# A change to a kernel

A Trainium2 kernel in raw Bass. Each change is traced through the code before it is run; then its result is given, and at the end why.

## The inputs

The reference program's inputs, by name, type and shape:

~~~text
L0_attn_x: float32 [8, 512, 128]
L0_attn_Wq: float32 [128, 1024]
L0_attn_Wk: float32 [128, 1024]
L0_attn_Wv: float32 [128, 1024]
L0_attn_Wo: float32 [1024, 128]
L0_attn_rel_emb: float32 [32, 16]
L0_ffn_gate_w: float32 [2, 128]
L0_ffn_w1: float32 [2, 128, 512]
L0_ffn_b1: float32 [2, 512]
L0_ffn_w2: float32 [2, 512, 128]
L0_ffn_b2: float32 [2, 128]
L0_ffn_sw1: float32 [128, 512]
L0_ffn_sb1: float32 [512]
L0_ffn_sw2: float32 [512, 128]
L0_ffn_sb2: float32 [128]
L0_c: float32 [8, 128]
L0_wmod: float32 [128, 768]
~~~

## The kernel

This version passes the check below. Parts that the changes do not touch are left out, as marked.

~~~python
from contextlib import ExitStack
import numpy as np
import concourse.bass as bass
from concourse import mybir
F32 = mybir.dt.float32
F16 = mybir.dt.float16
BF16 = mybir.dt.bfloat16
ALU = mybir.AluOpType
ACT = mybir.ActivationFunctionType
AXX = mybir.AxisListType.X
P = 128
B, S, D = 8, 512, 128
H, DK = 16, 64
TPB = S // P
TILES = B * TPB
PAIRS = H // 2
ITERS = B * PAIRS
RING = 3
UNROLL = 6
LOOPS = (ITERS - 4) // UNROLL
HID, EXPERTS = 512, 3
HC = HID // P
CHUNKS = EXPERTS * HC
EPS = 1e-5
BUCKETS, EXACT = 32, 8
FAR = 91
BAND = 2 * FAR + P - 2
OFFS = 2 * (FAR + P - 2) + 1
M_ROW = DK
M_SCALE = 32.0
FAR_ROW = M_ROW + 1
WQ, WK, WV, WO = 0, 1024, 2048, 3072
W1 = 4096
W2 = W1 + EXPERTS * HID
WCOLS = W2 + EXPERTS * HC * D
POOL_LO = (3,)
DVE_LO = (0, 1, 2)
def band_of(kt):
    first = P * kt - FAR + 1
    q0, q1 = max(0, first), min(S, first + BAND)
    return q0, q1, q0 - first
def bucket_of(n):
    a = abs(n)
    b = a if a < EXACT else EXACT + sum(a * a >= 64 * 2 ** j for j in range(1, EXACT))
    return b + (BUCKETS // 2 if n < 0 else 0)
def shape_constants():
# ... lines 47 to 55 left out
    for j in range(TPB):
        for side in range(2):
            for part in range(2):
# ... lines 59 to 61 left out
                rowmask[r, 3 + j] = 1
                indicator[r] = (q <= P * j - FAR) if side == 0 else (q >= P * j + P - 1 + FAR)
    return {"ident": np.eye(P, dtype=np.float32), "onehot": onehot, "select": select,
            "rowmask": rowmask, "indicator": indicator}
def adaln_program(nc, ins, consts, out):
    x_d = ins["L0_attn_x"].rearrange("b s d -> (b s) d").rearrange("(t p) d -> p t d", p=P)
    out_d = out.rearrange("b s d -> (b s) d").rearrange("(t p) d -> p t d", p=P)
    bias_scratch = nc.dram_tensor("bias_scratch", (P, H, OFFS), F32, kind="Internal").ap()
    ctx = ExitStack()
    with ctx:
        ctx.enter_context(nc.allow_non_contiguous_dma(reason="small transposed vectors"))
        def sb(name, shape, dt=F32):
            return ctx.enter_context(nc.sbuf_tensor(name, shape, dt))
        def sem(name):
            return ctx.enter_context(nc.semaphore(name))
        bank = [ctx.enter_context(nc.psum_tensor(f"bank{i}", [P, 512], F32)) for i in range(8)]
# ... lines 78 to 87 left out
        pair_lo = sb("pair_lo", [P, 2 * S], F16)
        q_hilo = sb("q_hilo", [P, RING * 2 * S], F16)
        q_ext = sb("q_ext", [P, RING * 2 * S], F16)
        k_hihi = sb("k_hihi", [P, RING * 2 * S], F16)
        VP = DK + 2
        v_hi = sb("v_hi", [P, RING * 2 * TPB * VP], F16)
        v_lo = sb("v_lo", [P, RING * 2 * TPB * DK], F16)
        probs = sb("probs", [P, 2 * TPB * S])
        probs_lo = sb("probs_lo", [P, 2 * TPB * S], F16)
# ... lines 97 to 99 left out
        ctx_n = sb("ctx_n", [P, TPB * P])
# ... lines 101 to 139 left out
        def mod_col(i, b):
            return mod[:, bass.ds(i * B + b, 1)]
# ... lines 142 to 150 left out
        far_rows = sem("far_rows")
        ln = [{k: sem(f"ln{ph}_{k}") for k in ("stats", "aggr", "eps", "rstd", "xn", "xT", "h32", "hi", "lo")}
              for ph in range(2)]
        (proj_done, scores_done, tops_done, top_done, topT_done, mrow_done, qkv_hi, qkv_lo, exp_done, band_done,
         lo_dve, lo_pool, pv_done, recip_done, norm_done, ctxT_done, ctx_out, ctx_lo, wo_done, wout_read,
         summed) = map(sem, ("proj_done", "scores_done", "tops_done", "top_done", "topT_done", "mrow_done", "qkv_hi",
                             "qkv_lo", "exp_done", "band_done", "lo_dve", "lo_pool", "pv_done", "recip_done",
                             "norm_done", "ctxT_done", "ctx_out", "ctx_lo", "wo_done", "wout_read", "summed"))
        attn_back, resid = sem("attn_back"), sem("resid")
        (gate_done, masked, up_done, hid_done, hid_lo_done, down_done, moe_done, moe_back, y_done) = map(
# ... lines 161 to 163 left out
        def st_bank(kt):
            return bank[kt % 2]
        def s_bank(t):
            return bank[2 + t % 2]
        PV, PROJ, TURN, WOUT = bank[4], bank[5], bank[6], bank[7]
        def slot(ring, hh):
            return (2 * ring + hh) * S
        def attention(eng, iteration):
            iteration(0, 0)
            iteration(1, 1)
            with eng.Fori(0, LOOPS) as j:
                for u in range(UNROLL):
                    iteration(UNROLL * j + 2 + u, 2 + u)
            iteration(ITERS - 2, ITERS - 2)
            iteration(ITERS - 1, ITERS - 1)
        def is_at(it, n):
            return isinstance(it, int) and it == n
        w_pieces = [
            (WQ, 1024, ins["L0_attn_Wq"]), (WK, 1024, ins["L0_attn_Wk"]), (WV, 1024, ins["L0_attn_Wv"]),
            (WO, 1024, ins["L0_attn_Wo"].rearrange("(g p) n -> p g n", p=P)),
            (W1, 1024, ins["L0_ffn_w1"].rearrange("e d h -> d e h")),
# ... lines 185 to 188 left out
        ATTN_PIECES = 4
        def w_part(t, o, n):
            if o in (WQ, WK):
                return t[:, o:o + n].rearrange("p (g d h) -> p g h d", h=2, d=DK)
            return t[:, o:o + n]
        def w_source(o, n):
            if o in (WQ, WK):
                return w_raw[:, o:o + n].rearrange("p (g h d) -> p g h d", h=2, d=DK)
            return w_raw[:, o:o + n]
        def w_view(o, n, src):
            t = w_raw[:, o:o + n]
            return t if len(src.shape) == 2 else t.rearrange("p (g n) -> p g n", n=src.shape[-1])
        @block.sync
        def _(sp):
# ... lines 203 to 213 left out
            sp.dma_start(exp_bias[:, :].rearrange("p (h c) -> p h c", h=H), toeplitz).then_inc(bias_in, 16)
            def max_row_in(n, ring, hh):
                sp.wait_ge(mrow_done, 2 * n + hh + 1)
                o = slot(ring, hh)
                sp.dma_start(q_ext[M_ROW:M_ROW + 1, o:o + S].rearrange("o (t c) -> o t c", c=P),
                             max_row[:, hh * P:hh * P + P]).then_inc(mrow_in[hh], 16)
            def spread(dst, src, done):
                sp.dma_start(dst.rearrange("p (h c) -> p h c", h=2), src).then_inc(done, 16)
            def spread_q(n, ring):
                o = slot(ring, 0)
                sp.wait_ge(qkv_hi, 3 * n + 1)
                spread(q_hilo[0:DK, o:o + 2 * S], pair_hi[:, 0:S], spread_a)
                spread(q_ext[0:DK, o:o + 2 * S], pair_hi[:, 0:S], spread_b)
                sp.wait_ge(qkv_lo, 3 * n + 1)
                spread(q_hilo[DK:P, o:o + 2 * S], pair_lo[:, 0:S], spread_a)
            def spread_k(n, ring):
                o = slot(ring, 0)
                sp.wait_ge(qkv_hi, 3 * n + 2)
                spread(k_hihi[0:DK, o:o + 2 * S], pair_hi[:, S:2 * S], spread_a)
                spread(k_hihi[DK:P, o:o + 2 * S], pair_hi[:, S:2 * S], spread_a)
                sp.wait_ge(qkv_lo, 3 * n + 2)
                at = (((n + PAIRS) << 1) & (2 * PAIRS - 2)) << 9
                spread(k_lo[0:DK, bass.ds(at, 2 * S)], pair_lo[:, S:2 * S], spread_b)
            def iteration(it, i):
                if not is_at(it, ITERS - 2) and not is_at(it, ITERS - 1):
                    spread_q(it + 2, (i + 2) % RING)
                max_row_in(it, i % RING, 1)
                if not is_at(it, ITERS - 2) and not is_at(it, ITERS - 1):
                    spread_k(it + 2, (i + 2) % RING)
                if not is_at(it, ITERS - 1):
                    max_row_in(it + 1, (i + 1) % RING, 0)
            sp.wait_ge(far_in, 16 * 2 * RING)
            spread_q(0, 0)
            spread_k(0, 0)
            max_row_in(0, 0, 0)
            spread_q(1, 1)
            spread_k(1, 1)
            attention(sp, iteration)
            with sp.Fori(0, B // 2) as j:
                for par in range(2):
# ... lines 254 to 260 left out
        def _(pool):
# ... lines 262 to 278 left out
            def layernorm(ph):
                s = ln[ph]
                pool.wait_ge(s["eps"], 1)
                pool.tensor_tensor(rstd[:, :], var_eps[:, :], minus_half[:, :], ALU.pow).then_inc(s["rstd"], 1)
                with pool.Fori(0, B // 2) as j:
                    for par in range(2):
                        b = 2 * j + par
                        pool.wait_ge(s["hi"], b + 1)
                        pool.tensor_tensor(hT_lo[:, bass.ds(b * S, S)], h32[:, par * S:par * S + S],
                                           hT_hi[:, bass.ds(b * S, S)], ALU.subtract).then_inc(s["lo"], 1)
            pool.wait_ge(fills, 1)
            layernorm(0)
            pool.wait_ge(w_lo_done, len(w_pieces))
            pool.memset(attn_T, 0.0).then_inc(summed, 1)
            pool.wait_ge(bias_in, 16)
            def numerators(n, hh, kts):
                g2 = ((n & (PAIRS - 1)) * 2 + hh) * BAND
                for kt in kts:
                    q0, q1, c0 = band_of(kt)
                    o = (hh * TPB + kt) * S
                    pool.wait_ge(exp_done, 8 * n + 4 * hh + kt + 1)
                    at = ((g2 << kt) >> kt) + c0
                    pool.tensor_tensor(probs[:, o + q0:o + q1], probs[:, o + q0:o + q1],
                                       exp_bias[:, bass.ds(at, q1 - q0)], ALU.mult).then_inc(band_done, 1)
                    if kt in POOL_LO:
                        pool.wait_ge(band_done, 8 * n + 4 * hh + kt + 1)
                        pool.tensor_tensor(probs_lo[:, o:o + S], probs[:, o:o + S],
                                           probs[:, o:o + S].bitcast(BF16)[:, 1:2 * S:2],
                                           ALU.subtract).then_inc(lo_pool, 1)
            def context_lo(n):
                pool.wait_ge(ctx_out, n + 1)
                pool.tensor_tensor(ctxT_lo[:, :], ctxT[:, :], ctxT[:, :].bitcast(BF16)[:, 1:2 * S:2],
                                   ALU.subtract).then_inc(ctx_lo, 1)
            def add_pairs(m):
                y = attn_T[:, bass.ds(((m >> 2) & (B - 1)) * S, S)]
                pool.wait_ge(wout_read, m + 2)
                pool.wait_ge(summed, m + 1)
                pool.tensor_tensor(y, y, attn_part[:, :], ALU.add).then_inc(summed, 1)
            def iteration(it, i):
                numerators(it, 0, range(TPB))
                if i % 2 == 1 and not is_at(it, 1):
                    add_pairs(it // 2 - 1 if isinstance(it, int) else (it >> 1) - 1)
                numerators(it, 1, (0, 1))
                if not is_at(it, 0):
                    context_lo(it - 1)
                numerators(it, 1, (2, 3))
            attention(pool, iteration)
            context_lo(ITERS - 1)
            add_pairs(ITERS // 2 - 1)
            layernorm(1)
        @block.scalar
        def _(act):
            act.dma_start(ident[:, :], consts["ident"]).then_inc(consts_in, 16)
            act.dma_start(onehot[:, :], consts["onehot"]).then_inc(consts_in, 16)
            act.dma_start(select[:, :], consts["select"]).then_inc(consts_in, 16)
            act.dma_start(rowmask[:, :], consts["rowmask"]).then_inc(consts_in, 16)
            for s in range(2 * RING):
                act.dma_start(q_ext[DK:P, s * S:s * S + S], consts["indicator"][DK:P, :]).then_inc(far_in, 16)
            act.wait_ge(small_in, 16 * 9)
            act.activation(cT[:, B:2 * B], cT[:, 0:B], ACT.Exp, scale=-1.0).then_inc(setup_act, 1)
# ... lines 339 to 343 left out
            def layernorm(ph):
                s = ln[ph]
                shift, scale = (0, 1) if ph == 0 else (3, 4)
                with act.Fori(0, B // 2) as j:
                    for par in range(2):
                        b = 2 * j + par
                        act.wait_ge(s["xT"], b + 1)
                        act.wait_ge(s["lo"], 2 * j)
                        act.activation(h32[:, par * S:par * S + S], bank[par][:, :], ACT.Identity,
                                       bias=mod_col(shift, b), scale=mod_col(scale, b)).then_inc(s["h32"], 1)
                        act.wait_ge(s["h32"], b + 1)
                        act.activation(hT_hi[:, bass.ds(b * S, S)], h32[:, par * S:par * S + S],
                                       ACT.Copy).then_inc(s["hi"], 1)
# ... lines 357 to 365 left out
            act.activation(k_lo[DK:P, :].rearrange("p (a c) -> p a c", c=P),
                           far_tile[DK:P, :].unsqueeze(2).to_broadcast([DK, H * TPB, P]),
                           ACT.Copy).then_inc(far_rows, 1)
            def exponentials(n, hh, kts):
                for kt in kts:
                    if kt == 0 and not (isinstance(n, int) and n == 0):
                        act.wait_ge(pv_done, 2 * n - 1 + hh)
                    o = (hh * TPB + kt) * S
                    act.wait_ge(scores_done, 8 * n + 4 * hh + kt + 1)
                    act.activation(probs[:, o:o + S], st_bank(kt)[:, :], ACT.Exp).then_inc(exp_done, 1)
            def pair_hi_part(n, k):
                act.wait_ge(proj_done, 3 * n + k + 1)
                if not (isinstance(n, int) and n == 0):
                    act.wait_ge(spread_a, 64 * n)
                    act.wait_ge(spread_b, 32 * n)
                act.activation(pair_hi[:, k * S:k * S + S], PROJ[:, :], ACT.Copy).then_inc(qkv_hi, 1)
            def v_hi_part(n, ring):
                act.wait_ge(proj_done, 3 * n + 3)
                o = ring * 2 * TPB * VP
                act.activation(v_hi[:, o:o + 2 * TPB * VP].rearrange("p (a c) -> p a c", c=VP)[:, :, 0:DK],
                               PROJ[:, :].rearrange("p (a c) -> p a c", c=DK), ACT.Copy).then_inc(qkv_hi, 1)
            def max_row_out(n, hh):
                act.wait_ge(topT_done, 2 * n + hh + 1)
                if not (isinstance(n, int) and n == 0):
                    act.wait_ge(mrow_in[hh], 16 * n)
                act.activation(max_row[:, hh * P:hh * P + P], TURN[0:TPB, 0:P], ACT.Copy,
                               scale=-1.0 / M_SCALE).then_inc(mrow_done, 1)
            def context_out(n):
                act.wait_ge(ctxT_done, n + 1)
                act.activation(ctxT[:, :], TURN[:, :], ACT.Copy).then_inc(ctx_out, 1)
            def attn_part_out(m):
                act.wait_ge(wo_done, 2 * m + 2)
                act.wait_ge(summed, m + 1)
                act.activation(attn_part[:, :], WOUT[:, :], ACT.Copy,
                               scale=gates[:, bass.ds((m >> 2) & (B - 1), 1)]).then_inc(wout_read, 1)
            def iteration(it, i):
                project, rate = not is_at(it, ITERS - 2) and not is_at(it, ITERS - 1), not is_at(it, ITERS - 1)
                if project:
                    pair_hi_part(it + 2, 0)
                max_row_out(it, 1)
                exponentials(it, 0, (0, 1, 2, 3))
                if i % 2 == 1 and not is_at(it, 1):
                    attn_part_out(it // 2 - 1 if isinstance(it, int) else (it >> 1) - 1)
                if project:
                    pair_hi_part(it + 2, 1)
                exponentials(it, 1, (0, 1))
                if not is_at(it, 0):
                    context_out(it - 1)
                exponentials(it, 1, (2, 3))
                if project:
                    v_hi_part(it + 2, (i + 2) % RING)
                if rate:
                    max_row_out(it + 1, 0)
            pair_hi_part(0, 0)
            pair_hi_part(0, 1)
            v_hi_part(0, 0)
            max_row_out(0, 0)
            pair_hi_part(1, 0)
            pair_hi_part(1, 1)
            v_hi_part(1, 1)
            attention(act, iteration)
            context_out(ITERS - 1)
            attn_part_out(ITERS // 2 - 1)
            layernorm(1)
            with act.Fori(0, B // 2) as j:
                for par in range(2):
                    b = 2 * j + par
                    for c in range(CHUNKS):
                        e = (2, 0, 1)[c // HC]
                        act.wait_ge(up_done, CHUNKS * b + c + 1)
                        if c >= 4:
                            act.wait_ge(down_done, CHUNKS * b + c - 3)
                        else:
                            act.wait_ge(down_done, CHUNKS * b)
                        act.activation(hid[:, (c % 4) * S:(c % 4) * S + S], bank[c % 2][:, :], ACT.Relu,
# ... lines 441 to 446 left out
        def _(dve):
# ... lines 448 to 475 left out
            def layernorm(ph):
                s = ln[ph]
                with dve.Fori(0, B // 2) as j:
                    for par in range(2):
                        b = 2 * j + par
                        xb = x[:, bass.ds(b * S, S)]
                        if ph == 1:
                            dve.wait_ge(attn_back, b + 1)
                            dve.tensor_tensor(xb, xb, bank[2 + par][:, :], ALU.add).then_inc(resid, 1)
                            dve.wait_ge(resid, b + 1)
                        for t in range(TPB):
                            dve.bn_stats(stats[:, bass.ds((b * TPB + t) * 6, 6)],
                                         x[:, bass.ds(b * S + t * P, P)]).then_inc(s["stats"], 1)
                dve.wait_ge(s["stats"], TILES)
                for n in range(TILES):
                    dve.bn_aggr(mean_var[:, 2 * n:2 * n + 2], stats[:, 6 * n:6 * n + 6]).then_inc(s["aggr"], 1)
                dve.wait_ge(s["aggr"], TILES)
                dve.tensor_scalar(var_eps[:, :], mean_var[:, 1:2 * TILES:2], EPS, None, ALU.add).then_inc(s["eps"], 1)
                dve.wait_ge(s["rstd"], 1)
                with dve.Fori(0, B // 2) as j:
                    for par in range(2):
                        b = 2 * j + par
                        dve.wait_ge(s["xT"], 2 * j)
                        for t in range(TPB):
                            n = b * TPB + t
                            dve.tensor_scalar(xn[:, par * S + t * P:par * S + t * P + P],
                                              x[:, bass.ds(b * S + t * P, P)], mean_var[:, bass.ds(2 * n, 1)],
                                              rstd[:, bass.ds(n, 1)], ALU.subtract, ALU.mult).then_inc(s["xn"], 1)
# ... lines 504 to 527 left out
            for e in range(2):
                sign = -1.0 if e == 0 else 1.0
                dve.tensor_scalar(ctx_n[:, e * P:e * P + P], ones[:, :], gateT[:, e:e + 1], sign, ALU.mult, ALU.mult)
            dve.drain()
# ... lines 532 to 539 left out
            for k, (o, n, _) in enumerate(w_pieces[ATTN_PIECES:]):
                dve.wait_ge(w_hi_done, ATTN_PIECES + k + 1)
                dve.tensor_tensor(w_part(w_lo, o, n), w_source(o, n), w_part(w_hi, o, n),
                                  ALU.subtract).then_inc(w_lo_done, 1)
            def top(n, hh, t):
                if t == 0 and not (isinstance(n, int) and n == 0):
                    dve.wait_ge(topT_done, 2 * n - 1 + hh)
                dve.wait_ge(tops_done, 8 * n + 4 * hh + t + 1)
                dve.reduce_max(row_max[:, hh * TPB + t:hh * TPB + t + 1], s_bank(t)[:, :], AXX).then_inc(top_done, 1)
            def lo(n, hh, kt):
                if kt in POOL_LO:
                    return
                o = (hh * TPB + kt) * S
                dve.wait_ge(band_done, 8 * n + 4 * hh + kt + 1)
                dve.tensor_tensor(probs_lo[:, o:o + S], probs[:, o:o + S],
                                  probs[:, o:o + S].bitcast(BF16)[:, 1:2 * S:2], ALU.subtract).then_inc(lo_dve, 1)
            def pair_lo_part(n, k):
                dve.wait_ge(qkv_hi, 3 * n + k + 1)
                dve.tensor_tensor(pair_lo[:, k * S:k * S + S], PROJ[:, :], pair_hi[:, k * S:k * S + S],
                                  ALU.subtract).then_inc(qkv_lo, 1)
            def v_lo_part(n, ring):
                dve.wait_ge(qkv_hi, 3 * n + 3)
                o, ol = ring * 2 * TPB * VP, ring * 2 * TPB * DK
                dve.tensor_tensor(v_lo[:, ol:ol + 2 * TPB * DK].rearrange("p (a c) -> p a c", c=DK),
                                  PROJ[:, :].rearrange("p (a c) -> p a c", c=DK),
                                  v_hi[:, o:o + 2 * TPB * VP].rearrange("p (a c) -> p a c", c=VP)[:, :, 0:DK],
                                  ALU.subtract).then_inc(qkv_lo, 1)
            def normalise(n, hh):
                pvv = PV[:, 0:TPB * (DK + 1)].rearrange("p (t c) -> p t c", c=DK + 1)
                dve.wait_ge(pv_done, 2 * n + hh + 1)
                dve.reciprocal(recip[:, :].unsqueeze(2), pvv[:, :, DK:DK + 1]).then_inc(recip_done, 1)
                dve.wait_ge(recip_done, 2 * n + hh + 1)
                dve.tensor_tensor(ctx_n[:, :].rearrange("p (t c) -> p t c", c=P)[:, :, hh * DK:hh * DK + DK],
                                  pvv[:, :, 0:DK], recip[:, :].unsqueeze(2).to_broadcast([P, TPB, DK]),
                                  ALU.mult).then_inc(norm_done, 1)
            def iteration(it, i):
                project, rate = not is_at(it, ITERS - 2) and not is_at(it, ITERS - 1), not is_at(it, ITERS - 1)
                if project:
                    pair_lo_part(it + 2, 0)
                if rate:
                    top(it + 1, 0, 0)
                    top(it + 1, 0, 1)
                lo(it, 0, 0)
                lo(it, 0, 1)
                if not is_at(it, 0):
                    normalise(it - 1, 1)
                lo(it, 0, 2)
                if project:
                    pair_lo_part(it + 2, 1)
                if rate:
                    top(it + 1, 0, 2)
                    top(it + 1, 0, 3)
                lo(it, 1, 0)
                if rate:
                    top(it + 1, 1, 0)
                lo(it, 1, 1)
                if rate:
                    top(it + 1, 1, 1)
                if project:
                    v_lo_part(it + 2, (i + 2) % RING)
                if rate:
                    top(it + 1, 1, 2)
                lo(it, 1, 2)
                normalise(it, 0)
                if rate:
                    top(it + 1, 1, 3)
            pair_lo_part(0, 0)
            pair_lo_part(0, 1)
            v_lo_part(0, 0)
            for hh in range(2):
                for t in range(TPB):
                    top(0, hh, t)
            pair_lo_part(1, 0)
            pair_lo_part(1, 1)
            v_lo_part(1, 1)
            attention(dve, iteration)
            normalise(ITERS - 1, 1)
            layernorm(1)
            with dve.Fori(0, B // 2) as j:
                for par in range(2):
                    b = 2 * j + par
                    dve.wait_ge(gate_done, b + 1)
                    for e in range(2):
                        for k, src in enumerate((hT_hi, hT_lo)):
                            o = (2 * e + k) * S
                            dve.scalar_tensor_tensor(xm[:, o:o + S], bank[3][:, :], 0.0,
                                                     src[:, bass.ds(b * S, S)],
                                                     ALU.is_gt if e == 1 else ALU.is_le,
                                                     ALU.mult).then_inc(masked, 1)
                    for c in range(CHUNKS):
# ... lines 630 to 639 left out
        def _(pe):
# ... lines 641 to 649 left out
            def layernorm(ph):
                s = ln[ph]
                with pe.Fori(0, B // 2) as j:
                    for par in range(2):
                        b = 2 * j + par
                        pe.wait_ge(s["h32"], 2 * j)
                        pe.wait_ge(s["xn"], TPB * b + TPB)
                        for t in range(TPB):
                            o = par * S + t * P
                            mm = pe.transpose(bank[par][:, t * P:t * P + P], xn[:, o:o + P], ident[:, :])
                        mm.then_inc(s["xT"], 1)
            layernorm(0)
            def q_or_k(n, w, count):
                b, g = (n >> 3) & (B - 1), n & (PAIRS - 1)
                if not (isinstance(n, int) and n == 0 and count == 0):
                    pe.wait_ge(qkv_lo, 3 * n + count)
                h_hi, h_lo = hT_hi[:, bass.ds(b * S, S)], hT_lo[:, bass.ds(b * S, S)]
                pe.matmul(PROJ[:, :], w_hi[:, bass.ds(w + g * P, P)], h_hi, start=True, stop=False)
                pe.matmul(PROJ[:, :], w_lo[:, bass.ds(w + g * P, P)], h_hi, start=False, stop=False)
                pe.matmul(PROJ[:, :], w_hi[:, bass.ds(w + g * P, P)], h_lo, start=False,
                          stop=True).then_inc(proj_done, 1)
            def v_proj(n):
                b, g = (n >> 3) & (B - 1), n & (PAIRS - 1)
                pe.wait_ge(qkv_lo, 3 * n + 2)
                wv_hi, wv_lo = w_hi[:, bass.ds(WV + g * P, P)], w_lo[:, bass.ds(WV + g * P, P)]
                for t in range(TPB):
                    o = PROJ[:, t * P:t * P + P]
                    h_hi, h_lo = hT_hi[:, bass.ds(b * S + t * P, P)], hT_lo[:, bass.ds(b * S + t * P, P)]
                    pe.matmul(o, h_hi, wv_hi, start=True, stop=False)
                    pe.matmul(o, h_hi, wv_lo, start=False, stop=False)
                    mm = pe.matmul(o, h_lo, wv_hi, start=False, stop=True)
                mm.then_inc(proj_done, 1)
            def rough_scores(n, ring, hh, t):
                idx = 8 * n + 4 * hh + t
                o = slot(ring, hh)
                if not (isinstance(n, int) and n == 0) or hh or t >= 2:
                    pe.wait_ge(top_done, idx - 1)
                if hh == 0 and t == 0:
                    pe.wait_ge(spread_a, 64 * n + 64)
                pe.matmul(s_bank(t)[:, :], q_hilo[:, o + t * P:o + t * P + P], k_hihi[:, o:o + S],
                          start=True, stop=True).then_inc(tops_done, 1)
            def scores(n, ring, hh, kt):
                idx = 8 * n + 4 * hh + kt
                o = slot(ring, hh)
                if not (isinstance(n, int) and n == 0) or hh or kt >= 2:
                    pe.wait_ge(exp_done, idx - 1)
                pe.matmul(st_bank(kt)[:, :], k_hihi[:, o + kt * P:o + kt * P + P], q_hilo[:, o:o + S],
                          start=True, stop=False)
                if kt == 0:
                    pe.wait_ge(mrow_in[hh], 16 * n + 16)
                    if hh == 0:
                        pe.wait_ge(spread_b, 32 * n + 32)
                pe.matmul(st_bank(kt)[:, :],
                          k_lo[:, bass.ds(((n & (PAIRS - 1)) * 2 + hh) * S + kt * P, P)],
                          q_ext[:, o:o + S], start=False, stop=True).then_inc(scores_done, 1)
            def turn_tops(n, hh):
                pe.wait_ge(top_done, 8 * n + 4 * hh + 4)
                if hh == 1:
                    pe.wait_ge(mrow_done, 2 * n + 1)
                elif not isinstance(n, int) or n > 1:
                    pe.wait_ge(ctx_out, n - 1)
                elif n == 1:
                    pe.wait_ge(mrow_done, 2)
                pe.transpose(TURN[0:TPB, 0:P], row_max[:, hh * TPB:hh * TPB + TPB], ident[:, :]).then_inc(topT_done, 1)
            def attend_waits(n, hh):
                pe.wait_ge(lo_dve, (2 * n + hh + 1) * len(DVE_LO))
                pe.wait_ge(lo_pool, (2 * n + hh + 1) * len(POOL_LO))
                pe.wait_ge(qkv_lo, 3 * n + 3)
                if not (isinstance(n, int) and n == 0 and hh == 0):
                    pe.wait_ge(norm_done, 2 * n + hh)
            def attend(n, ring, hh, tiles):
                if 0 in tiles:
                    attend_waits(n, hh)
                for t in tiles:
                    o = t * (DK + 1)
                    for kt in range(TPB):
                        a = (ring * TPB + kt) * 2 + hh
                        vh, vl = v_hi[:, a * VP:a * VP + DK + 1], v_lo[:, a * DK:a * DK + DK]
                        pcol = (hh * TPB + kt) * S + t * P
                        p_hi = probs[:, pcol:pcol + P].bitcast(BF16)[:, 1:2 * P:2]
                        pe.matmul(PV[:, o:o + DK + 1], p_hi, vh, start=kt == 0, stop=False)
                        pe.matmul(PV[:, o:o + DK], p_hi, vl, start=False, stop=False)
                        mm = pe.matmul(PV[:, o:o + DK + 1], probs_lo[:, pcol:pcol + P], vh, start=False,
                                       stop=kt == TPB - 1)
                if TPB - 1 in tiles:
                    mm.then_inc(pv_done, 1)
            def turn_context(n):
                pe.wait_ge(norm_done, 2 * n + 2)
                if not (isinstance(n, int) and n == ITERS - 1):
                    pe.wait_ge(mrow_done, 2 * n + 4)
                for t in range(TPB):
                    mm = pe.transpose(TURN[:, t * P:t * P + P], ctx_n[:, t * P:t * P + P], ident[:, :])
                mm.then_inc(ctxT_done, 1)
            def out_product(n, odd):
                g = n & (PAIRS - 1)
                c_hi = ctxT[:, :].bitcast(BF16)[:, 1:2 * S:2]
                pe.wait_ge(ctx_lo, n + 1)
                if not odd:
                    pe.wait_ge(wout_read, (n >> 1) + 1)
                pe.matmul(WOUT[:, :], w_hi[:, bass.ds(WO + g * P, P)], c_hi, start=not odd, stop=False)
                pe.matmul(WOUT[:, :], w_lo[:, bass.ds(WO + g * P, P)], c_hi, start=False, stop=False)
                pe.matmul(WOUT[:, :], w_hi[:, bass.ds(WO + g * P, P)], ctxT_lo[:, :], start=False,
                          stop=odd).then_inc(wo_done, 1)
            def iteration(it, i):
                ring, nxt, nring = i % RING, it + 1, (i + 1) % RING
                after, last = not is_at(it, 0), is_at(it, ITERS - 1)
                project, rate = not last and not is_at(it, ITERS - 2), not last
                if project:
                    q_or_k(it + 2, WQ, 0)
                turn_tops(it, 1)
                if rate:
                    rough_scores(nxt, nring, 0, 0)
                    rough_scores(nxt, nring, 0, 1)
                scores(it, ring, 0, 0)
                scores(it, ring, 0, 1)
                scores(it, ring, 0, 2)
                scores(it, ring, 0, 3)
                if after:
                    attend(it - 1, (i - 1) % RING, 1, (0, 1, 2, 3))
                if project:
                    q_or_k(it + 2, WK, 1)
                scores(it, ring, 1, 0)
                if rate:
                    rough_scores(nxt, nring, 0, 2)
                scores(it, ring, 1, 1)
                if rate:
                    rough_scores(nxt, nring, 0, 3)
                if after:
                    turn_context(it - 1)
                scores(it, ring, 1, 2)
                if rate:
                    rough_scores(nxt, nring, 1, 0)
                scores(it, ring, 1, 3)
                if project:
                    v_proj(it + 2)
                if rate:
                    turn_tops(nxt, 0)
                    rough_scores(nxt, nring, 1, 1)
                attend(it, ring, 0, (0, 1))
                if rate:
                    rough_scores(nxt, nring, 1, 2)
                attend(it, ring, 0, (2, 3))
                if after:
                    out_product(it - 1, odd=i % 2 == 0)
                if rate:
                    rough_scores(nxt, nring, 1, 3)
            pe.wait_ge(ln[0]["lo"], B)
            pe.wait_ge(w_lo_done, ATTN_PIECES)
            pe.wait_ge(setup_dve, 8)
            q_or_k(0, WQ, 0)
            q_or_k(0, WK, 1)
            v_proj(0)
            for hh in range(2):
                for t in range(TPB):
                    rough_scores(0, 0, hh, t)
            pe.wait_ge(setup_act, 3)
            turn_tops(0, 0)
            q_or_k(1, WQ, 0)
            q_or_k(1, WK, 1)
            v_proj(1)
            pe.wait_ge(far_in, 16 * 2 * RING)
            pe.wait_ge(far_rows, 1)
            attention(pe, iteration)
            attend(ITERS - 1, (ITERS - 1) % RING, 1, (0, 1, 2, 3))
            turn_context(ITERS - 1)
            out_product(ITERS - 1, odd=True)
            pe.wait_ge(summed, ITERS // 2 + 1)
            for b in range(B):
                if b >= 2:
                    pe.wait_ge(resid, b - 1)
                for t in range(TPB):
                    o = b * S + t * P
                    mm = pe.transpose(bank[2 + b % 2][:, t * P:t * P + P], attn_T[:, o:o + P], ident[:, :])
                mm.then_inc(attn_back, 1)
            layernorm(1)
            def up(b, c):
                e = (2, 0, 1)[c // HC]
                w = W1 + e * HID + (c % HC) * P
                if e == 2:
                    x_hi, x_lo = hT_hi[:, bass.ds(b * S, S)], hT_lo[:, bass.ds(b * S, S)]
                else:
                    x_hi, x_lo = xm[:, 2 * e * S:2 * e * S + S], xm[:, (2 * e + 1) * S:(2 * e + 2) * S]
                    if c % HC == 0:
                        pe.wait_ge(masked, 4 * b + 2 * e + 2)
                hb = bank[c % 2]
                if c >= 2:
                    pe.wait_ge(hid_done, CHUNKS * b + c - 1)
                else:
                    pe.wait_ge(hid_done, CHUNKS * b)
                pe.matmul(hb[:, :], w_hi[:, w:w + P], x_hi, start=True, stop=False)
                pe.matmul(hb[:, :], w_lo[:, w:w + P], x_hi, start=False, stop=False)
                pe.matmul(hb[:, :], w_hi[:, w:w + P], x_lo, start=False, stop=True).then_inc(up_done, 1)
            def down(b, c):
                e = (2, 0, 1)[c // HC]
                w = W2 + (e * HC + c % HC) * D
                o = (c % 4) * S
                h_hi = hid[:, o:o + S].bitcast(BF16)[:, 1:2 * S:2]
                pe.wait_ge(hid_lo_done, CHUNKS * b + c + 1)
                if c == 0:
                    pe.wait_ge(moe_done, b)
                pe.matmul(bank[2][:, :], w_hi[:, w:w + P], h_hi, start=c == 0, stop=False)
                pe.matmul(bank[2][:, :], w_lo[:, w:w + P], h_hi, start=False, stop=False)
                pe.matmul(bank[2][:, :], w_hi[:, w:w + P], hid_lo[:, o:o + S], start=False,
                          stop=c == CHUNKS - 1).then_inc(down_done, 1)
            pe.wait_ge(ln[1]["lo"], B)
            pe.wait_ge(w_lo_done, len(w_pieces))
            pe.wait_ge(setup_dve, 13)
            with pe.Fori(0, B) as b:
                pe.wait_ge(masked, 4 * b)
                for e in range(2):
                    g_hi, g_lo = gate_hi[:, e * P:e * P + P], gate_lo[:, e * P:e * P + P]
                    h_hi, h_lo = hT_hi[:, bass.ds(b * S, S)], hT_lo[:, bass.ds(b * S, S)]
                    pe.matmul(bank[3][:, :], g_hi, h_hi, start=e == 0, stop=False)
                    pe.matmul(bank[3][:, :], g_lo, h_hi, start=False, stop=False)
                    mm = pe.matmul(bank[3][:, :], g_hi, h_lo, start=False, stop=e == 1)
                mm.then_inc(gate_done, 1)
                for c in range(CHUNKS + 2):
# ... lines 867 to 875 left out
_INS = ['L0_attn_x', 'L0_attn_Wq', 'L0_attn_Wk', 'L0_attn_Wv', 'L0_attn_Wo', 'L0_attn_rel_emb', 'L0_ffn_gate_w',
        'L0_ffn_w1', 'L0_ffn_b1', 'L0_ffn_w2', 'L0_ffn_b2', 'L0_ffn_sw1', 'L0_ffn_sb1', 'L0_ffn_sw2', 'L0_ffn_sb2',
        'L0_c', 'L0_wmod']
def kernel(**inputs):
    import concourse.bacc as bacc
    from concourse.bass_utils import run_bass_kernel_spmd
    nc = bacc.Bacc("TRN2", target_bir_lowering=False, num_devices=1)
    arrays, ins, consts = {}, {}, {}
    for name in _INS:
        a = np.ascontiguousarray(inputs[name])
        arrays[f"in_{name}"] = a
        ins[name] = nc.dram_tensor(f"in_{name}", a.shape, mybir.dt.from_np(a.dtype), kind="ExternalInput").ap()
    for name, a in shape_constants().items():
        arrays[f"const_{name}"] = a
        consts[name] = nc.dram_tensor(f"const_{name}", a.shape, mybir.dt.from_np(a.dtype), kind="ExternalInput").ap()
    out = nc.dram_tensor("out_y", (B, S, D), F32, kind="ExternalOutput").ap()
# ... lines 892 to 895 left out
~~~

## The check

Each version is built for the chip and then run in the instruction-level simulator with its race detector on. The run must end, and the outputs must be finite and agree with the reference within bounds. A version can fail by a data race, a semaphore race, a deadlock, NaN or inf, wrong values, a read of memory that it has not written, or a refusal by the build. The simulator fills memory that was never written with NaN and refuses most reads of bytes that still belong to an earlier tile.

## Change 1, to the kernel above

~~~diff
--- before.py
+++ after.py
@@ -235,10 +235,9 @@
                 at = (((n + PAIRS) << 1) & (2 * PAIRS - 2)) << 9
                 spread(k_lo[0:DK, bass.ds(at, 2 * S)], pair_lo[:, S:2 * S], spread_b)
             def iteration(it, i):
+                max_row_in(it, i % RING, 1)
                 if not is_at(it, ITERS - 2) and not is_at(it, ITERS - 1):
                     spread_q(it + 2, (i + 2) % RING)
-                max_row_in(it, i % RING, 1)
-                if not is_at(it, ITERS - 2) and not is_at(it, ITERS - 1):
                     spread_k(it + 2, (i + 2) % RING)
                 if not is_at(it, ITERS - 1):
                     max_row_in(it + 1, (i + 1) % RING, 0)
@@ -291,9 +290,9 @@
             pool.wait_ge(w_lo_done, len(w_pieces))
             pool.memset(attn_T, 0.0).then_inc(summed, 1)
             pool.wait_ge(bias_in, 16)
-            def numerators(n, hh, kts):
+            def numerators(n, hh):
                 g2 = ((n & (PAIRS - 1)) * 2 + hh) * BAND
-                for kt in kts:
+                for kt in range(TPB):
                     q0, q1, c0 = band_of(kt)
                     o = (hh * TPB + kt) * S
                     pool.wait_ge(exp_done, 8 * n + 4 * hh + kt + 1)
@@ -315,14 +314,14 @@
                 pool.wait_ge(summed, m + 1)
                 pool.tensor_tensor(y, y, attn_part[:, :], ALU.add).then_inc(summed, 1)
             def iteration(it, i):
-                numerators(it, 0, range(TPB))
+                if not is_at(it, 0) and not is_at(it, 1):
+                    context_lo(it - 2)
+                numerators(it, 0)
+                numerators(it, 1)
                 if i % 2 == 1 and not is_at(it, 1):
                     add_pairs(it // 2 - 1 if isinstance(it, int) else (it >> 1) - 1)
-                numerators(it, 1, (0, 1))
-                if not is_at(it, 0):
-                    context_lo(it - 1)
-                numerators(it, 1, (2, 3))
             attention(pool, iteration)
+            context_lo(ITERS - 2)
             context_lo(ITERS - 1)
             add_pairs(ITERS // 2 - 1)
             layernorm(1)
@@ -400,22 +399,20 @@
                                scale=gates[:, bass.ds((m >> 2) & (B - 1), 1)]).then_inc(wout_read, 1)
             def iteration(it, i):
                 project, rate = not is_at(it, ITERS - 2) and not is_at(it, ITERS - 1), not is_at(it, ITERS - 1)
+                exponentials(it, 0, (0, 1, 2, 3))
+                max_row_out(it, 1)
                 if project:
                     pair_hi_part(it + 2, 0)
-                max_row_out(it, 1)
-                exponentials(it, 0, (0, 1, 2, 3))
+                    pair_hi_part(it + 2, 1)
+                exponentials(it, 1, (0, 1, 2, 3))
                 if i % 2 == 1 and not is_at(it, 1):
                     attn_part_out(it // 2 - 1 if isinstance(it, int) else (it >> 1) - 1)
-                if project:
-                    pair_hi_part(it + 2, 1)
-                exponentials(it, 1, (0, 1))
+                if rate:
+                    max_row_out(it + 1, 0)
                 if not is_at(it, 0):
                     context_out(it - 1)
-                exponentials(it, 1, (2, 3))
                 if project:
                     v_hi_part(it + 2, (i + 2) % RING)
-                if rate:
-                    max_row_out(it + 1, 0)
             pair_hi_part(0, 0)
             pair_hi_part(0, 1)
             v_hi_part(0, 0)
@@ -569,50 +566,49 @@
                 dve.wait_ge(pv_done, 2 * n + hh + 1)
                 dve.reciprocal(recip[:, :].unsqueeze(2), pvv[:, :, DK:DK + 1]).then_inc(recip_done, 1)
                 dve.wait_ge(recip_done, 2 * n + hh + 1)
+                if hh == 0 and not is_at(n, 0):
+                    dve.wait_ge(ctxT_done, n)
                 dve.tensor_tensor(ctx_n[:, :].rearrange("p (t c) -> p t c", c=P)[:, :, hh * DK:hh * DK + DK],
                                   pvv[:, :, 0:DK], recip[:, :].unsqueeze(2).to_broadcast([P, TPB, DK]),
                                   ALU.mult).then_inc(norm_done, 1)
             def iteration(it, i):
                 project, rate = not is_at(it, ITERS - 2) and not is_at(it, ITERS - 1), not is_at(it, ITERS - 1)
+                top(it, 1, 0)
+                top(it, 1, 1)
+                if not is_at(it, 0):
+                    normalise(it - 1, 0)
+                top(it, 1, 2)
+                top(it, 1, 3)
+                lo(it, 0, 0)
+                lo(it, 0, 1)
                 if project:
                     pair_lo_part(it + 2, 0)
-                if rate:
-                    top(it + 1, 0, 0)
-                    top(it + 1, 0, 1)
-                lo(it, 0, 0)
-                lo(it, 0, 1)
-                if not is_at(it, 0):
-                    normalise(it - 1, 1)
                 lo(it, 0, 2)
                 if project:
                     pair_lo_part(it + 2, 1)
                 if rate:
+                    top(it + 1, 0, 0)
+                    top(it + 1, 0, 1)
+                if not is_at(it, 0):
+                    normalise(it - 1, 1)
+                if rate:
                     top(it + 1, 0, 2)
                     top(it + 1, 0, 3)
                 lo(it, 1, 0)
-                if rate:
-                    top(it + 1, 1, 0)
                 lo(it, 1, 1)
-                if rate:
-                    top(it + 1, 1, 1)
+                lo(it, 1, 2)
                 if project:
                     v_lo_part(it + 2, (i + 2) % RING)
-                if rate:
-                    top(it + 1, 1, 2)
-                lo(it, 1, 2)
-                normalise(it, 0)
-                if rate:
-                    top(it + 1, 1, 3)
             pair_lo_part(0, 0)
             pair_lo_part(0, 1)
             v_lo_part(0, 0)
-            for hh in range(2):
-                for t in range(TPB):
-                    top(0, hh, t)
+            for t in range(TPB):
+                top(0, 0, t)
             pair_lo_part(1, 0)
             pair_lo_part(1, 1)
             v_lo_part(1, 1)
             attention(dve, iteration)
+            normalise(ITERS - 1, 0)
             normalise(ITERS - 1, 1)
             layernorm(1)
             with dve.Fori(0, B // 2) as j:
@@ -704,12 +700,13 @@
                           q_ext[:, o:o + S], start=False, stop=True).then_inc(scores_done, 1)
             def turn_tops(n, hh):
                 pe.wait_ge(top_done, 8 * n + 4 * hh + 4)
-                if hh == 1:
-                    pe.wait_ge(mrow_done, 2 * n + 1)
+                if hh == 0:
+                    if not is_at(n, 0):
+                        pe.wait_ge(mrow_done, 2 * n)
                 elif not isinstance(n, int) or n > 1:
                     pe.wait_ge(ctx_out, n - 1)
-                elif n == 1:
-                    pe.wait_ge(mrow_done, 2)
+                else:
+                    pe.wait_ge(mrow_done, 2 * n + 1)
                 pe.transpose(TURN[0:TPB, 0:P], row_max[:, hh * TPB:hh * TPB + TPB], ident[:, :]).then_inc(topT_done, 1)
             def attend_waits(n, hh):
                 pe.wait_ge(lo_dve, (2 * n + hh + 1) * len(DVE_LO))
@@ -735,8 +732,12 @@
                     mm.then_inc(pv_done, 1)
             def turn_context(n):
                 pe.wait_ge(norm_done, 2 * n + 2)
-                if not (isinstance(n, int) and n == ITERS - 1):
-                    pe.wait_ge(mrow_done, 2 * n + 4)
+                if is_at(n, ITERS - 1):
+                    pe.wait_ge(ctx_out, ITERS - 1)
+                elif is_at(n, ITERS - 2):
+                    pe.wait_ge(mrow_done, 2 * ITERS)
+                else:
+                    pe.wait_ge(mrow_done, 2 * n + 5)
                 for t in range(TPB):
                     mm = pe.transpose(TURN[:, t * P:t * P + P], ctx_n[:, t * P:t * P + P], ident[:, :])
                 mm.then_inc(ctxT_done, 1)
@@ -754,54 +755,52 @@
                 ring, nxt, nring = i % RING, it + 1, (i + 1) % RING
                 after, last = not is_at(it, 0), is_at(it, ITERS - 1)
                 project, rate = not last and not is_at(it, ITERS - 2), not last
+                scores(it, ring, 0, 0)
+                scores(it, ring, 0, 1)
+                rough_scores(it, ring, 1, 0)
+                rough_scores(it, ring, 1, 1)
+                scores(it, ring, 0, 2)
+                rough_scores(it, ring, 1, 2)
+                scores(it, ring, 0, 3)
+                rough_scores(it, ring, 1, 3)
+                if after:
+                    attend(it - 1, (i - 1) % RING, 1, (0, 1))
+                turn_tops(it, 1)
+                if after:
+                    attend(it - 1, (i - 1) % RING, 1, (2, 3))
                 if project:
                     q_or_k(it + 2, WQ, 0)
-                turn_tops(it, 1)
+                if after and not is_at(it, 1):
+                    out_product(it - 2, odd=i % 2 == 1)
+                if project:
+                    q_or_k(it + 2, WK, 1)
+                scores(it, ring, 1, 0)
+                scores(it, ring, 1, 1)
                 if rate:
                     rough_scores(nxt, nring, 0, 0)
                     rough_scores(nxt, nring, 0, 1)
-                scores(it, ring, 0, 0)
-                scores(it, ring, 0, 1)
-                scores(it, ring, 0, 2)
-                scores(it, ring, 0, 3)
-                if after:
-                    attend(it - 1, (i - 1) % RING, 1, (0, 1, 2, 3))
-                if project:
-                    q_or_k(it + 2, WK, 1)
-                scores(it, ring, 1, 0)
+                scores(it, ring, 1, 2)
                 if rate:
                     rough_scores(nxt, nring, 0, 2)
-                scores(it, ring, 1, 1)
+                scores(it, ring, 1, 3)
                 if rate:
                     rough_scores(nxt, nring, 0, 3)
+                attend(it, ring, 0, (0, 1))
+                if rate:
+                    turn_tops(nxt, 0)
+                attend(it, ring, 0, (2, 3))
                 if after:
                     turn_context(it - 1)
-                scores(it, ring, 1, 2)
-                if rate:
-                    rough_scores(nxt, nring, 1, 0)
-                scores(it, ring, 1, 3)
                 if project:
                     v_proj(it + 2)
-                if rate:
-                    turn_tops(nxt, 0)
-                    rough_scores(nxt, nring, 1, 1)
-                attend(it, ring, 0, (0, 1))
-                if rate:
-                    rough_scores(nxt, nring, 1, 2)
-                attend(it, ring, 0, (2, 3))
-                if after:
-                    out_product(it - 1, odd=i % 2 == 0)
-                if rate:
-                    rough_scores(nxt, nring, 1, 3)
             pe.wait_ge(ln[0]["lo"], B)
             pe.wait_ge(w_lo_done, ATTN_PIECES)
             pe.wait_ge(setup_dve, 8)
             q_or_k(0, WQ, 0)
             q_or_k(0, WK, 1)
             v_proj(0)
-            for hh in range(2):
-                for t in range(TPB):
-                    rough_scores(0, 0, hh, t)
+            for t in range(TPB):
+                rough_scores(0, 0, 0, t)
             pe.wait_ge(setup_act, 3)
             turn_tops(0, 0)
             q_or_k(1, WQ, 0)
@@ -810,6 +809,7 @@
             pe.wait_ge(far_in, 16 * 2 * RING)
             pe.wait_ge(far_rows, 1)
             attention(pe, iteration)
+            out_product(ITERS - 2, odd=False)
             attend(ITERS - 1, (ITERS - 1) % RING, 1, (0, 1, 2, 3))
             turn_context(ITERS - 1)
             out_product(ITERS - 1, odd=True)
~~~

### Trace

1. The hunks, in order.
 - SP `iteration`: `max_row_in(it, .., 1)` moves ahead of `spread_q` (max_row, q_ext, mrow_in).
 - Pool: `numerators` takes all four kt; `context_lo(it - 2)` opens the trip and `add_pairs` closes it; a `context_lo(ITERS - 2)` is added after the loop (ctxT, ctxT_lo, attn_T).
 - ACT: order becomes exponentials 0, max_row_out(it,1), both pair_hi, exponentials 1, attn_part_out, max_row_out(it+1,0), context_out(it-1), v_hi.
 - DVE: `normalise` gains a ctxT_done wait. hh=1 tops move into their own trip, and `normalise(.., 0)` moves one trip later with an epilogue call.
 - PE: new waits in `turn_tops` and `turn_context` (TURN, bank 6). hh=1 rough scores move into their own trip, `attend(it-1, 1)` is split, `out_product` lags by two, and prologue and epilogue follow.

2. Do SP and ACT still serve each other? `max_row_in(it,1)` waits mrow_done 2it+2, which is `max_row_out(it,1)`. ACT reaches that after exponentials(it,0), and it needs topT_done 2it+2 from `turn_tops(it,1)`. ACT increments run (0,0), (0,1), (1,0), (1,1), so the numbering holds. `pair_hi_part(it+2,0)` waits spread_a 64(it+2). At it=0 that is 128, from the spreads of 0 and 1 in SP's prologue; at it=5 it is 448, from trips through 6, issued by SP trip 4. No cycle appears. The max_row rewrite is held by `act.wait_ge(mrow_in[hh], 16 * n)`.

3. Does a spread overwrite a live ring slot? `spread_q(it+2)` fills ring (it-1)%3. The last readers are scores and rough scores of it-1, now all on PE in trips up to it-1. The spread waits qkv_hi, which follows proj_done of `q_or_k(it+2)` later on PE. The Trainium skill's TensorE page states that matmuls complete in program order, so the count covers those reads. The same chain covers k_hihi. For v_hi and v_lo, `attend(it-1,1)` precedes `v_proj(it+2)`, whose proj_done gates both rewrites.

4. Does `scores(it,0,0)` read q_hilo before it lands? It has no spread_a wait itself. `rough_scores(it,ring,0,0)` ran earlier on PE (trip it-1, or the prologue) with `pe.wait_ge(spread_a, 64 * n + 64)`, which covers both heads. The k_lo matmul keeps its spread_b and mrow_in waits. Covered.

5. Banks 2 and 3. `rough_scores(it,..,1,0)` waits top_done 8it+3, so top (it,0,2) has read bank 2. `rough_scores(nxt,..,0,0)` waits 8it+7, so top (it,1,2) has too. DVE issues tops in count order: prologue 0..3, trip 0 gives 4..7, then 8..11. For row_max, `top(n,1,0)` waits topT_done 2n, which is turn_tops(n-1,1), and `top(n,0,0)` waits 2n-1, which is turn_tops(n-1,0). Both are the last readers of their columns.

6. TURN, the bank with most new waits. PE order is turn_tops(it,1), turn_tops(it+1,0), turn_context(it-1), turn_tops(it+1,1).
 - n=0, hh=1 waits mrow_done 1; n=1 waits 3, which is max_row_out(1,0). No context was turned before that.
 - n=2, hh=1 waits ctx_out 1: context_out(0) drained the turn_context(0) of trip 1.
 - hh=0 waits mrow_done 2n, which is max_row_out(n-1,1).
 - turn_context(0) waits mrow_done 5, which is max_row_out(2,0). turn_context(61), in trip 62, waits 127, which is max_row_out(63,0). turn_context(62) waits 128, which is max_row_out(63,1). turn_context(63) waits ctx_out 63.
 
 Each names the last ACT read of the bank.

7. Can the 2n+5 wait hang? It needs ACT past exponentials(it,1) and attn_part_out. The four scores precede on PE. attn_part_out at odd it waits wo_done it-1, from `out_product(it-2)` earlier in the same PE trip. Its summed wait m+1 comes from add_pairs(m-1), two Pool trips before. turn_tops(it+1,0) also precedes. No cycle.

8. ctx_n: is the delayed normalise safe? `normalise(n,0)` now waits ctxT_done n, which is turn_context(n-1), so the overwrite follows the transposes. turn_context(n-1) sits in PE trip n and normalise(n,0) in DVE trip n+1, so it is available. The n=0 call in trip 1 needs none. At the end, normalise(63,0) waits 63, which PE trip 63 supplies.

9. PV. `attend(it-1,1)` waits norm_done 2it-1. DVE reaches normalise(it-1,0) after tops (it,1,0) and (it,1,1), whose matmuls precede the attend. `attend(it,0)` waits 2it, from normalise(it-1,1). Ahead of that on DVE stand lo(it,0,*), both pair_lo parts and tops (it+1,0,0..1), and every PE instruction they need precedes attend(it,0). Does the split mix accumulation groups? Each t finishes its own group before the next start, and turn_tops writes bank 6, so the split changes nothing in bank 4.

10. ctxT and ctxT_lo. context_out(it-1) overwrites ctxT after ctxT_done it. turn_context(it-1) follows out_product(it-2) on PE, and that waited ctx_lo it-1, so both the PE and the Pool reader are finished. context_lo(it-2) waits ctx_out it-1, which follows turn_context(it-2), itself behind out_product(it-3) in PE trip it-1; ctxT_lo is therefore free.

11. WOUT parity. At i odd, n=it-2 is odd, and `odd=i % 2 == 1` agrees. Trip 2 starts with n=0 and wout_read 1, the same first value as before; its initial increment is in left-out lines. n=2 in trip 4 waits 2, from attn_part_out(0) in trip 3. Epilogue: out_product(62, odd=False) waits wout_read 32, from attn_part_out(30) in trip 63; out_product(63) then raises wo_done to 64 for attn_part_out(31). Pool's add_pairs(30) and (31) bring summed to 33, matching `ITERS // 2 + 1`.

12. probs reuse: exponentials(n,0) wait pv_done 2n-1 and exponentials(n,1) wait 2n, the attends of n-1, both earlier on PE. probs_lo writers sit behind exp_done and band_done, so they inherit that order. PROJ: q_or_k(n,WQ) waits v_lo of n-1, WK waits pair_lo 0 and v_proj waits pair_lo 1. DVE issues them in that order, and lo(it,0,0..1) before pair_lo needs only exponentials(it,0).

13. Weighing: no operand shape or dtype changes, all call sites match the new `numerators(n, hh)`, and no unordered access or cycle appeared. Left-out setup lines are untouched. The riskiest new access is turn_context writing TURN after turn_tops(it+1,0); `pe.wait_ge(mrow_done, 2 * n + 5)` closes it. The ctx_n rewrite is closed by `dve.wait_ge(ctxT_done, n)`. The forecast is a pass.

Verdict before the run: it passes the check (chance of passing: 90 in 100).

### Result

The version passed the check.

## Why change 1 passed

A near version failed with a data race:

~~~text
RaceCondition: Single-core race (core 0)
WRITE(ctx_n) without proper synchronization with prior op READ(ctx_n) which is PE instruction #9387, but this WRITE is only synchronized with PE instructions through #9386.
Prior Instruction I-6866 :  PE Matmult wait:S[mrow_done]>=128 out=[dt.float32@bank6_set:[[512, 128], [1, 128]]] in=[dt.float32@ident_sb_set:[[128, 128], [1, 128]], dt.float32@ctx_n_set:[[512, 128], [1, 128]]] start_tensor_calc=True stop_tensor_calc=True is_transpose=True tile_size=(128, 128) tile_position=(0, 0) 
[cut]
~~~

From that version to this one:

~~~diff
--- before.py
+++ after.py
@@ -567,4 +567,6 @@
                 dve.reciprocal(recip[:, :].unsqueeze(2), pvv[:, :, DK:DK + 1]).then_inc(recip_done, 1)
                 dve.wait_ge(recip_done, 2 * n + hh + 1)
+                if hh == 0 and not is_at(n, 0):
+                    dve.wait_ge(ctxT_done, n)
                 dve.tensor_tensor(ctx_n[:, :].rearrange("p (t c) -> p t c", c=P)[:, :, hh * DK:hh * DK + DK],
                                   pvv[:, :, 0:DK], recip[:, :].unsqueeze(2).to_broadcast([P, TPB, DK]),
~~~

The rule is in the code: a rewrite of ctx_n must wait on an increment that follows the transposes reading it. Before the change, `turn_context(it - 1)` stood ahead of `attend(it, ring, 0, ..)` on PE, so `pv_done` in `normalise(it, 0)` covered it. The change puts `turn_context(it - 1)` after that attend, and `pv_done` no longer does.

In trips 2 to 63, `normalise(it - 1, 0)` follows `top(it, 1, 0)`. Its `tops_done` comes from a rough score issued after `turn_context(it - 2)`, so those calls were ordered even in the near version. The epilogue's `normalise(ITERS - 1, 0)` has no such top before it; its nearest wait on PE is `pv_done` 127, raised by the last matmul of `attend(63, .., 0, (2, 3))`.

The message fits. The read carries `S[mrow_done]>=128`, which is 2 * ITERS, used on PE by `turn_context(62)` alone. PE #9387 is the first transpose and #9386 likely the attend matmul before it. The message as printed does not name the writer; it is likely `normalise(63, 0)`.

The line `dve.wait_ge(ctxT_done, n)` asks for 63, reached when the last transpose of `turn_context(62)` completes. By the TensorE page matmuls complete in program order, so all four reads are then done. The pass shows the checker content; a chip is not run.

The trace in hindsight. The forecast was right. Step 8 decided it: the wait `ctxT_done n` and the count 63 at the last call, which PE trip 63 supplies. It did not separate the trips that the tops already order from the epilogue call that only the new line orders.

Step 12 is false where it says `lo(it,0,0..1)` "needs only exponentials(it,0)". Those calls wait `band_done` 8it+1 and 8it+2, raised by Pool, which from trip 2 first runs `context_lo(it - 2)` with its wait `ctx_out` it-1. That increment is from ACT trip it-1, so no cycle results.

Step 11 leaned on a left-out initial increment of `wout_read`; the run that ended settles that doubt in the simulator.

To carry over. When a buffer's reader is moved behind the instruction whose semaphore used to guard the rewrite, recheck every call of the writer, the epilogue call above all, since waits of neighbouring work may order the loop trips and be missing there.
